# Rebalancing the shared-expert prologue against the tail: two more chunks ahead of the routed loop, one-hots all on the Vector engine, new pacing for combine, gathers and weight conversion

A Trainium2 kernel in raw Bass, reviewed for correctness before it was run.

## The reference

~~~python
import numpy as np
import jax
import jax.numpy as jnp
def _softmax(x, axis=-1):
    return jax.nn.softmax(x, axis=axis)
def _gelu(x):
    return jax.nn.gelu(x, approximate=True)
def _silu(x):
    return jax.nn.silu(x)
def _sigmoid(x):
    return jax.nn.sigmoid(x)
def _layernorm(x, axis=-1, eps=1e-05):
    m = jnp.mean(x, axis=axis, keepdims=True)
    v = jnp.var(x, axis=axis, keepdims=True)
    return (x - m) / jnp.sqrt(v + eps)
def _scatter_add(tgt, idx, src, axis=0):
    return tgt.at[idx].add(src)
def _segment_sum(src, seg, n):
    return jax.ops.segment_sum(src, seg, n)
kernel_name = 'mk_xattn_ffn_d1_seqx_r2_09bacb'
def setup_inputs(seed: int=0):
    np.random.seed(seed)
    _w = jnp.asarray
    def _rec_inputs():
        import jax
        import jax.numpy as jnp
        _rk = jax.random.key(seed)
        x = 7.22e-05 + 1 * jax.random.normal(jax.random.fold_in(_rk, 1), (2, 2048, 512), jnp.float32)
        _lenS = 2048 - jax.random.randint(jax.random.fold_in(_rk, 7), (2,), 0, max(1, 2048 // 4) + 1, jnp.int32)
        _lenS2 = 128 - jax.random.randint(jax.random.fold_in(_rk, 8), (2,), 0, max(1, 128 // 4) + 1, jnp.int32)
        _ctx_1024P = jax.random.normal(jax.random.fold_in(_rk, 11), (2, 16, 512), jnp.float32)
        _ctx_1024c = jax.random.dirichlet(jax.random.fold_in(_rk, 511), 0.3 * jnp.ones((16,), jnp.float32), (2, 128))
        _ctx_1024t = jnp.einsum('bsk,bkd->bsd', _ctx_1024c, _ctx_1024P)
        _ctx_1024t = _ctx_1024t * jax.lax.rsqrt(jnp.mean(jnp.square(_ctx_1024t)) + 1e-12) * 0.953939
        ctx_1024 = 4.13588e-05 + 0.999923 * (_ctx_1024t + 0.3 * jax.random.normal(jax.random.fold_in(_rk, 611), (2, 128, 512), jnp.float32))
        return (x, ctx_1024)
    x, ctx_1024 = _rec_inputs()
    def _L0_xattn_setup():
        import math
        import jax, jax.numpy as jnp
        import numpy as np
        H = 16
        D_MODEL = 512
        DK = D_MODEL // H
        K_FACTOR = 2
        def _time_delay_agg_inference(v, corr):
            B, _, _, L = v.shape
            top_k = min(int(K_FACTOR * math.log(L)), L)
            mean_value = jnp.mean(corr, axis=(1, 2))
            weights, delay = jax.lax.top_k(mean_value, top_k)
            tmp_corr = jax.nn.softmax(weights, axis=-1)
            idx = (delay[:, :, None] + jnp.arange(L)) % L
            gathered = jnp.take_along_axis(v[:, None], idx[:, :, None, None, :], axis=-1)
            return jnp.einsum('bk,bkhdl->bhdl', tmp_corr, gathered)
        key = jax.random.key(seed)
        ks = jax.random.split(key, 11)
        B, L, D = (4, 1024, D_MODEL)
        s = 1.0 / math.sqrt(D)
        return {'queries': jax.random.normal(ks[0], (B, L, D), jnp.float32), 'keys': jax.random.normal(ks[1], (B, L, D), jnp.float32), 'values': jax.random.normal(ks[2], (B, L, D), jnp.float32), 'Wq': jax.random.normal(ks[3], (D, H * DK), jnp.float32) * s, 'bq': jnp.zeros((H * DK,), jnp.float32), 'Wk': jax.random.normal(ks[4], (D, H * DK), jnp.float32) * s, 'bk': jnp.zeros((H * DK,), jnp.float32), 'Wv': jax.random.normal(ks[5], (D, H * DK), jnp.float32) * s, 'bv': jnp.zeros((H * DK,), jnp.float32), 'Wo': jax.random.normal(ks[6], (H * DK, D), jnp.float32) * s, 'bo': jnp.zeros((D,), jnp.float32)}
    _L0_xattn_all = _L0_xattn_setup()
    _L0_xattn_in = {k: v for k, v in _L0_xattn_all.items() if k in ('Wq', 'bq', 'Wk', 'bk', 'Wv', 'bv', 'Wo', 'bo')}
    del _L0_xattn_all
    def _L0_ffn_setup():
        import jax, jax.numpy as jnp
        import numpy as np
        E = 16
        G = 4
        EPG = E // G
        K = 4
        TOPK_GROUP = 2
        PER_GROUP_K = K // TOPK_GROUP
        def _route(xf, router_w, correction_bias):
            S = xf.shape[0]
            logits = xf @ router_w.T
            scores = jax.nn.sigmoid(logits)
            sb = scores + correction_bias
            grp_top = jax.lax.top_k(sb.reshape(S, G, EPG), PER_GROUP_K)[0]
            group_scores = grp_top.sum(axis=-1)
            _, group_idx = jax.lax.top_k(group_scores, TOPK_GROUP)
            group_mask = jnp.zeros((S, G), sb.dtype).at[jnp.arange(S)[:, None], group_idx].set(1.0)
            score_mask = jnp.broadcast_to(group_mask[:, :, None], (S, G, EPG)).reshape(S, E)
            masked = jnp.where(score_mask > 0, sb, -jnp.inf)
            _, topk_idx = jax.lax.top_k(masked, K)
            w = jnp.take_along_axis(scores, topk_idx, axis=1)
            w = w / (w.sum(axis=-1, keepdims=True) + 1e-20)
            return (topk_idx, w, scores)
        key = jax.random.key(seed)
        ks = jax.random.split(key, 9)
        B, T, C, H, HS = (2, 512, 512, 128, 1024)
        std = 0.02
        return {'x': jax.random.normal(ks[0], (B, T, C), jnp.float32), 'router_w': jax.random.normal(ks[1], (E, C), jnp.float32) * std, 'correction_bias': jnp.zeros((E,), jnp.float32), 'gate_w': jax.random.normal(ks[2], (E, C, H), jnp.float32) * std, 'up_w': jax.random.normal(ks[3], (E, C, H), jnp.float32) * std, 'down_w': jax.random.normal(ks[4], (E, H, C), jnp.float32) * std, 'shared_gate_w': jax.random.normal(ks[5], (HS, C), jnp.float32) * std, 'shared_up_w': jax.random.normal(ks[6], (HS, C), jnp.float32) * std, 'shared_down_w': jax.random.normal(ks[7], (C, HS), jnp.float32) * std}
    _L0_ffn_all = _L0_ffn_setup()
    _L0_ffn_in = {k: v for k, v in _L0_ffn_all.items() if k in ('router_w', 'correction_bias', 'gate_w', 'up_w', 'down_w', 'shared_gate_w', 'shared_up_w', 'shared_down_w')}
    del _L0_ffn_all
    return {'x': x, 'ctx_1024': ctx_1024, 'L0_xattn_Wq': _L0_xattn_in['Wq'], 'L0_xattn_bq': _L0_xattn_in['bq'], 'L0_xattn_Wk': _L0_xattn_in['Wk'], 'L0_xattn_bk': _L0_xattn_in['bk'], 'L0_xattn_Wv': _L0_xattn_in['Wv'], 'L0_xattn_bv': _L0_xattn_in['bv'], 'L0_xattn_Wo': _L0_xattn_in['Wo'], 'L0_xattn_bo': _L0_xattn_in['bo'], 'L0_ffn_router_w': _L0_ffn_in['router_w'], 'L0_ffn_correction_bias': _L0_ffn_in['correction_bias'], 'L0_ffn_gate_w': _L0_ffn_in['gate_w'], 'L0_ffn_up_w': _L0_ffn_in['up_w'], 'L0_ffn_down_w': _L0_ffn_in['down_w'], 'L0_ffn_shared_gate_w': _L0_ffn_in['shared_gate_w'], 'L0_ffn_shared_up_w': _L0_ffn_in['shared_up_w'], 'L0_ffn_shared_down_w': _L0_ffn_in['shared_down_w']}
def reference(x, ctx_1024, L0_xattn_Wq, L0_xattn_bq, L0_xattn_Wk, L0_xattn_bk, L0_xattn_Wv, L0_xattn_bv, L0_xattn_Wo, L0_xattn_bo, L0_ffn_router_w, L0_ffn_correction_bias, L0_ffn_gate_w, L0_ffn_up_w, L0_ffn_down_w, L0_ffn_shared_gate_w, L0_ffn_shared_up_w, L0_ffn_shared_down_w):
    import jax
    import jax.numpy as jnp
    def _L0_xattn_ref(queries, keys, values, Wq, bq, Wk, bk, Wv, bv, Wo, bo):
        import math
        import jax, jax.numpy as jnp
        import numpy as np
        H = 16
        D_MODEL = 512
        DK = D_MODEL // H
        K_FACTOR = 2
        def _time_delay_agg_inference(v, corr):
            B, _, _, L = v.shape
            top_k = min(int(K_FACTOR * math.log(L)), L)
            mean_value = jnp.mean(corr, axis=(1, 2))
            weights, delay = jax.lax.top_k(mean_value, top_k)
            tmp_corr = jax.nn.softmax(weights, axis=-1)
            idx = (delay[:, :, None] + jnp.arange(L)) % L
            gathered = jnp.take_along_axis(v[:, None], idx[:, :, None, None, :], axis=-1)
            return jnp.einsum('bk,bkhdl->bhdl', tmp_corr, gathered)
        B, Lq, _ = queries.shape
        Lk = keys.shape[1]
        q = (queries @ Wq + bq).reshape(B, Lq, H, DK)
        k = (keys @ Wk + bk).reshape(B, Lk, H, DK)
        v = (values @ Wv + bv).reshape(B, Lk, H, DK)
        if Lq > Lk:
            pad = ((0, 0), (0, Lq - Lk), (0, 0), (0, 0))
            k = jnp.pad(k, pad)
            v = jnp.pad(v, pad)
        else:
            k = k[:, :Lq]
            v = v[:, :Lq]
        qt = jnp.transpose(q, (0, 2, 3, 1))
        kt = jnp.transpose(k, (0, 2, 3, 1))
        vt = jnp.transpose(v, (0, 2, 3, 1))
        qf = jnp.fft.rfft(qt)
        kf = jnp.fft.rfft(kt)
        c = qf.real * kf.real + 1j * -(qf.imag * kf.imag)
        corr = jnp.fft.irfft(c, n=Lq).astype(qt.dtype)
        agg = _time_delay_agg_inference(vt, corr)
        out = jnp.transpose(agg, (0, 3, 1, 2)).reshape(B, Lq, H * DK)
        return out @ Wo + bo
    def _L0_ffn_ref(x, router_w, correction_bias, gate_w, up_w, down_w, shared_gate_w, shared_up_w, shared_down_w):
        import jax, jax.numpy as jnp
        import numpy as np
        E = 16
        G = 4
        EPG = E // G
        K = 4
        TOPK_GROUP = 2
        PER_GROUP_K = K // TOPK_GROUP
        def _route(xf, router_w, correction_bias):
            S = xf.shape[0]
            logits = xf @ router_w.T
            scores = jax.nn.sigmoid(logits)
            sb = scores + correction_bias
            grp_top = jax.lax.top_k(sb.reshape(S, G, EPG), PER_GROUP_K)[0]
            group_scores = grp_top.sum(axis=-1)
            _, group_idx = jax.lax.top_k(group_scores, TOPK_GROUP)
            group_mask = jnp.zeros((S, G), sb.dtype).at[jnp.arange(S)[:, None], group_idx].set(1.0)
            score_mask = jnp.broadcast_to(group_mask[:, :, None], (S, G, EPG)).reshape(S, E)
            masked = jnp.where(score_mask > 0, sb, -jnp.inf)
            _, topk_idx = jax.lax.top_k(masked, K)
            w = jnp.take_along_axis(scores, topk_idx, axis=1)
            w = w / (w.sum(axis=-1, keepdims=True) + 1e-20)
            return (topk_idx, w, scores)
        B, T, C = x.shape
        S = B * T
        xf = x.reshape(S, C)
        sg = xf @ shared_gate_w.T
        su = xf @ shared_up_w.T
        shared_out = jax.nn.silu(sg) * su @ shared_down_w.T
        topk_idx, w, _scores = _route(xf, router_w, correction_bias)
        combine = jnp.zeros((S, E), xf.dtype).at[jnp.arange(S)[:, None], topk_idx].add(w)
        g = jnp.einsum('sc,ech->esh', xf, gate_w)
        u = jnp.einsum('sc,ech->esh', xf, up_w)
        h = jax.nn.silu(g) * u
        hw = h * combine.T[:, :, None]
        routed = jnp.einsum('esh,ehc->sc', hw, down_w)
        return (shared_out + routed).reshape(B, T, C)
    x = x + _L0_xattn_ref(_layernorm(x, axis=-1), ctx_1024, ctx_1024, L0_xattn_Wq, L0_xattn_bq, L0_xattn_Wk, L0_xattn_bk, L0_xattn_Wv, L0_xattn_bv, L0_xattn_Wo, L0_xattn_bo)
    x = x + _L0_ffn_ref(_layernorm(x, axis=-1), L0_ffn_router_w, L0_ffn_correction_bias, L0_ffn_gate_w, L0_ffn_up_w, L0_ffn_down_w, L0_ffn_shared_gate_w, L0_ffn_shared_up_w, L0_ffn_shared_down_w)
    return x
_drawn_inputs = setup_inputs
def setup_inputs(seed=0):
    import zlib
    import numpy as np
    out = dict(_drawn_inputs(seed))
    spreads = {'L0_xattn_bq': (0.0, 0.8),
     'L0_xattn_bk': (0.0, 0.344),
     'L0_xattn_bv': (0.0, 0.775),
     'L0_xattn_bo': (0.0, 0.1),
     'L0_ffn_correction_bias': (0.0, 0.741)}
    factors = {'L0_ffn_router_w': 5.891,
     'L0_ffn_gate_w': 4.701,
     'L0_ffn_up_w': 4.613,
     'L0_ffn_down_w': 4.617}
    for name, (base, spread) in spreads.items():
        noise = np.random.default_rng([zlib.crc32(name.encode()), seed]).standard_normal(out[name].shape)
        drawn = base * np.exp(spread * noise) if base else spread * noise
        out[name] = jnp.asarray(drawn.astype(out[name].dtype))
    for name, factor in factors.items():
        out[name] = (out[name] * factor).astype(out[name].dtype)
    return out
~~~

## The kernel before

This version passed the check below.

Parts that the change does not touch are left out, as marked.

~~~python
from contextlib import ExitStack
import numpy as np
import concourse.bass as bass
from concourse import mybir
F32 = mybir.dt.float32
F16 = mybir.dt.float16
ALU = mybir.AluOpType
ACT = mybir.ActivationFunctionType
AX_X = mybir.AxisListType.X
P = 128
B, L, D = 2, 2048, 512
M = 128
TOP_K = int(2 * np.log(L))
E, H = 16, 128
GROUPS, PER_GROUP, TOP_GROUPS, TOP_E = 4, 4, 2, 4
HS = 1024
SH = HS // H
KC = D // P
S = B * L
T = S // P
TB = 4
NB = S // (P * TB)
BLK = P * TB
NA = L // P
PTW = M + L + M
EARLY = L - BLK
STEPS = (((0, L // 2), (L // 2, EARLY)), ((0, EARLY),))
EPS = 1e-5
WS = 64.0
NP = S * TOP_E
BLOCKS = (NP + E * (P - 1)) // P
COLUMNS = BLOCKS + BLOCKS % 2
UNROLLED = 8
LOOPED = BLOCKS // UNROLLED - 1
WITH = 2
AHEAD = 36
CUT = AHEAD // SH
HALF = NB // B
ORDER = (0, 2, 1, 3)
TURN_AT = (0, 2, 1, 3)
CW = 16
ATTEND = {1: 2, 3: 3, 5: 4, 7: 5, 9: 6, 11: 7}
NORM = {0: 1, **{g + 2: n for g, n in ATTEND.items()}}
THIRD_AHEAD = (3, 5)
ROUTE = {2: 1, **{g + 4: n for g, n in ATTEND.items()}}
CONVERT = {15: 1, **{g: 1 for g in range(17, 24)}, **{g: 1 for g in (24, 25, 26, 28, 29, 31, 33, 34)}}
PLACES = 22
HOT = {26 + n: (TB * n, TB * n + TB) for n in range(8)}
BLOCKS_BY_POOL = 2
LOW_BEHIND = {25: (8, 9), 26: (10,), 28: (11,), 29: (12,), 31: (13,), 33: (14, 15)}
LAST = range(AHEAD, S // BLK * SH)
OLD = (0, 5, 5, 6)
OLD_IN = {0: (0, 1), 1: (2, 3), 4: (4, 5), 6: (6, 7), 10: (8, 9), 11: (10, 11), 18: (12, 13), 19: (14, 15)}
X1_IN = {-1: (20, 21), 0: (22, 23), 7: (24, 25), 8: (26, 27), 15: (28, 29), 16: (30, 31)}
TURN_IN = {6: (5, 6, 7, 9), 7: (12, 13, 14, 17)}
PARTS_AT = (0, 5, 6, 5, 4, 4, 5, 6, 5, 4, 4, 5, 6, 5, 4, 4, 5, 6, 5, 4, 4, 5, 6, 5, 4, 4, 5, 3)
RING = 4
PACE = (5, 8)
SUM_AT = {(0, 0, 10): 1, (0, 0, 11): 2, **{(0, 1, n): i + 3 for i, n in enumerate((0, 1, 3, 4, 6, 7, 9, 10))},
          (1, 0, 11): 0, **{(1, 1, n): n + 11 for n in range(NA - 11)}}
WEIGHTS = {1: (3, 4), 2: (5,), 4: (6,), 5: (7,)}
WARM = 4
ID_MID = S / 2.0
ROUND = 12582912.0
GONE = -3.0e38
C_ID, C_ONES, C_J0, C_J1, C_IS, C_T = 0, 128, 132, 260, 388, 516
C_END = C_T + NA * P
R_EXP, R_BLK, R_TRI = 0, E, E + COLUMNS
R_END = R_TRI + P
def constants():
    c = np.zeros((P, C_END), np.float32)
    eye = np.eye(P, dtype=np.float32)
    c[:, C_ID:C_ID + P] = eye
    c[:, C_ONES:C_ONES + 4] = [1, 1, 1, -1]
    c[0, C_J0] = 1
    c[:, C_J1:C_J1 + P][1:, 1:] = eye[1:, 1:][::-1]
# ... lines 77 to 100 left out
def build(nc, x, ctxT, wk, wqT, wv, wo, biases, bo, cb, routerT, gu_w, dn_w, const, const_r, out):
    with ExitStack() as ctx:
        def sem(name):
            return ctx.enter_context(nc.semaphore(name))
        KB = 1024
        R1, R2, R3 = 48 * KB, 96 * KB, 65280
        arena = ctx.enter_context(nc.sbuf_tensor("arena", [P, (R1 + R2 + R3) // 4], F32))
# ... lines 108 to 165 left out
        top8_e = view(o + 91 * KB, [T, 8])
        picked = [view(o + 92 * KB + KB * i, [T * E], F16) for i in range(TOP_E)]
        hot_row = [view(o2 + KB * i, [TOP_E, P], F16) for i in range(4)]
        hot_blk = [view(o2 + 4 * KB + 2 * COLUMNS * TOP_E * i, [TOP_E, COLUMNS], F16) for i in range(3)]
        hot_blk.append(view(o1 + 8 * KB, [TOP_E, COLUMNS], F16))
        xgT = view(o3, [2, 2 * KC, P], F16)
        xd = [xg[:, 3, :], view(o1 + 4 * KB, [2 * D], F16)]
# ... lines 173 to 175 left out
        r_hb, r_hT = view(o3 + 10 * KB, [2, 2, H], F16), view(o3 + 11 * KB, [2, 2, P], F16)
        ybuf = [view(o + 8 * KB * r, [TOP_E, D]) for r in range(RING)]
        old = [view(o + 8 * KB * (RING + k), [TB, D]) for k in range(CUT)]
        xt_end = view(o + 88 * KB, [2 * KC, BLK], F16)
        x1_end = {CUT: x1b, **{k: view(o + 8 * KB * (RING + k - 1), [TB, D]) for k in range(CUT + 1, NB)}}
        o4 = o3 + 12 * KB
        small = view(o4, [(R1 + R2 + R3 - o4) // 4])
# ... lines 183 to 212 left out
        even_w = little(2 * NA)
        pair_slot, pair_w, pair_blk = little(NP // P), little(NP // P), little(NP // P)
        meanT, masked, weights = pair_slot, pair_blk, pair_w
        cand, chosen_l = little(CW), little(CW + 1)
        row_of = little(NP // P, I32)
# ... lines 218 to 224 left out
        weights16 = little(2 * P, F16).rearrange("p (v n) -> p v n", v=2)
        places16 = little(COLUMNS, F16)
        token_id = little(T)
        token_now = little(8, I32)
        load_e, nblk, first_a, first_b, last_blk = (early[:, E * i:E * i + E] for i in range(5))
        bank = [ctx.enter_context(nc.psum_tensor(f"bank{i}", [P, 512], F32)) for i in range(8)]
        bank16 = [bk[:, :].bitcast(F16) for bk in bank]
        pt_dram = nc.dram_tensor("pt_dram", [B, P, PTW], F32)
        g_dram = nc.dram_tensor("g_dram", [B, 2, M + L], F16)
        xr_dram = nc.dram_tensor("xr_dram", [S, 2 * D], F16)
        x1_dram = nc.dram_tensor("x1_dram", [S, D], F32)
        x1s_dram = nc.dram_tensor("x1s_dram", [CUT, P, TB, D], F32)
        y_dram = nc.dram_tensor("y_dram", [BLOCKS * P, D], F32)
# ... lines 238 to 249 left out
        def item(d, i):
# ... lines 251 to 253 left out
            return d.rearrange("a p t n -> (a p) t n")
        def skewed(b, start, pitch, first, end):
            return bass.AP(pt_dram, b * P * PTW + start + first, [[pitch, P], [1, end - first]])
        s_const, s_tables, s_kw2 = sem("identity_in"), sem("tables_in"), sem("wk_in_2")
        s_kw, s_qw, s_vw, s_ow = (sem(n) for n in ("wk_in", "wq_in", "wv_in", "wo_in"))
# ... lines 259 to 279 left out
        s_mv, s_rstd = sem("moments_ready"), sem("rstd_ready")
        s_xn0, s_hi0, s_lo0 = sem("block0_xn2_ready"), sem("block0_hi_ready"), sem("block0_lo_ready")
        s_var2, s_std2, s_xn2 = sem("var2_ready"), sem("std2_ready"), sem("xn2_ready")
        s_hi, s_lo = sem("xn2_hi_ready"), sem("xn2_lo_ready")
        s_tp2 = sem("xn2_turned")
        s_lg, s_lgs, s_lgl = sem("logits_done"), sem("logits_saved"), sem("low_logits_saved")
        s_x1w = sem("x1_written")
        s_xrw = [sem("xr_written0"), sem("xr_written1")]
        s_stage = [sem(f"stage_in{i}") for i in range(4)]
        s_stage_r = [sem("routed_stage_in0"), sem("routed_stage_in1")]
        s_whi, s_wlo = sem("shared_w_hi"), sem("shared_w_lo")
        s_wrd_r = sem("routed_w_read")
        s_whi_r, s_wlo_r = sem("routed_w_hi"), sem("routed_w_lo")
        s_rt = sem("router_split")
        s_sig, s_chosen, s_rank = sem("scores_ready"), sem("chosen_ready"), sem("ranks_done")
        s_sofar = sem("chosen_so_far_ready")
        s_expert, s_picked = sem("block_experts_ready"), sem("picked_used")
        s_hot, s_hot_used, s_tok = sem("one_hot_ready"), sem("one_hot_used"), sem("tokens_ready")
        s_hot_p = sem("one_hot_ready_by_pool")
        s_token_now = sem("tokens_copied")
        s_ids = sem("token_ids_ready")
        s_dve = sem("dve_step")
        s_xt, s_x1i = sem("xt_in"), sem("x1_in")
        s_r0, s_r0a, s_r0d = sem("rows0_turned"), sem("rows0_saved_by_act"), sem("rows0_saved_by_dve")
        s_xq = {k: sem(f"xt_quarters_in{k}") for k in TURN_IN}
        s_sg, s_su, s_ss, s_sh32 = sem("shared_gate"), sem("shared_up"), sem("shared_silu"), sem("shared_h32")
        s_shh, s_shl, s_sd = sem("shared_h_hi"), sem("shared_h_lo"), sem("shared_down")
        s_x1s, s_x1sw = sem("x1s_ready"), sem("x1s_written")
        s_xg = [sem(f"rows_gathered{r}") for r in range(3)]
        s_xd, s_dt = ([sem(f"fourth_rows_{n}{h}") for h in range(2)] for n in ("gathered", "turned"))
        s_tx, s_txe = sem("rows_turned"), sem("turned_rows_saved")
        s_rg, s_rs, s_rh = sem("routed_gate_up"), sem("routed_silu"), sem("routed_h32")
        s_ht, s_hte = sem("routed_h_turned"), sem("routed_h_turned_saved")
        s_rhh, s_rhl = sem("routed_h_hi"), sem("routed_h_lo")
        s_rd, s_ye = sem("routed_down"), sem("y_saved")
        s_yw = [sem(f"y_written{r}") for r in range(4)]
        s_yg = [sem(f"y_gathered{r}") for r in range(RING)]
        s_old = [sem(f"x1s_in{k}") for k in range(CUT)]
        s_x1e = [sem(f"x1_in_late{k}") for k in range(NB - CUT - 1)]
        s_ylast = [sem(f"last_y_gathered{e}") for e in range(TOP_E)]
        s_cmb = sem("result_added")
        s_out = sem("out_written")
        turns = []
        for k, olds in enumerate(OLD):
            turns += [(CUT + k, (CUT + k) * TB + t) for t in range(TB)]
            turns += [(CUT + k, m) for m in range(sum(OLD[:k]), sum(OLD[:k + 1]))]
        of_block = [[n for n, (k, m) in enumerate(turns) if k == CUT + b] for b in range(len(OLD))]
        def result(m):
            return old[m // TB][:, m % TB, :] if m < CUT * TB else x1_end[m // TB][:, m % TB, :]
        block = ctx.enter_context(nc.Block())
        PARTS = ((0, 0), (0, 1), (1, 0))
        GATE_UP = ((0, 1), (6, 7))
        BANKS_FREE = (2, 0, 3, 1)
        FIRST_G = (3, 4, 5, 6)
# ... lines 334 to 346 left out
        def _(sp):
# ... lines 348 to 421 left out
            def x1s_out(k):
                sp.wait_ge(s_x1s, TB * (k + 1))
                sp.dma_start(x1s_dram[k], x1b).then_inc(s_x1sw, 16)
            def routed_weights(n, j):
# ... lines 426 to 515 left out
            turn_fourth(0, 0)
            sp.wait_ge(s_sd, AHEAD)
            turn_fourth(1, 1)
            for s in range(BLOCKS):
# ... lines 520 to 522 left out
            sp.wait_ge(s_rd, BLOCKS)
            sp.wait_ge(s_x1sw, 16 * CUT)
            def old_in(k, t):
                sp.dma_start(old[k][:, t, :], x1s_dram[k][:, t, :]).then_inc(s_old[k], 16)
            def x1_late_in(k, t):
                sp.dma_start(x1_end[k][:, t, :], x1_rows[k][:, t, :]).then_inc(s_x1e[k - CUT - 1], 16)
            def result_out(m):
                sp.dma_start(out_tiles[m], result(m)).then_inc(s_out, 16)
            def own_out(k):
                for t in range(TB):
                    sp.wait_ge(s_x1s, TB * (k + 1) + t + 1)
                    result_out(k * TB + t)
            def loads(n):
                for t in OLD_IN.get(n, ()):
                    old_in(t // TB, t % TB)
                for t in X1_IN.get(n, ()):
# ... lines 539 to 545 left out
            for n, (k, m) in enumerate(turns):
                sp.wait_ge(s_cmb, TOP_E * (n + 1))
                if m < CUT * TB:
                    result_out(m)
                loads(n)
                if k > CUT and n == of_block[k - CUT][2]:
                    own_out(k - 1)
            own_out(NB - 1)
            sp.wait_ge(s_out, 16 * T)
        @block.tensor
        def _(pe):
# ... lines 557 to 580 left out
            SUMS = (bank[6][:, 0:2 * NA], bank[4][:, 0:2 * NA])
# ... lines 582 to 767 left out
            def shared_down(g):
                c = g % SH
                pe.wait_ge(s_shl, g + 1)
                if c == 0:
                    pe.wait_ge(s_x1s, g // SH * TB)
                for t in range(TB):
                    for n, (hv, wp) in enumerate(PARTS):
                        last = mm(bank[2 + t][:, :], s_hb[:, g % 2, hv, t * P:t * P + P], (dn_hi_s, dn_lo_s)[wp][:, c, :],
                                  start=(c == 0 and n == 0), stop=((c == SH - 1 or g == AHEAD - 1) and n == 2))
                last.then_inc(s_sd, 1)
            def places():
                pe.wait_ge(s_sofar, 1)
                mm(bank[6][:, :], tri16, chosen, start=True, stop=False)
                mm(bank[6][:, :], ones16, before_tile[:, 0:T * E], start=False, stop=True)
                mm(bank[7][:, 0:E], ones16, so_far[:, (T - 1) * E:T * E], start=True, stop=True).then_inc(s_rank, 1)
            def tokens(tiles):
                for t in range(*tiles):
                    pe.wait_ge(s_hot, t + 1)
                    pe.wait_ge(s_hot_p, t + 1)
                    for i in range(TOP_E):
                        last = mm(bank[6][:, 0:COLUMNS], hot_row[t % 4][:, i, :], hot_blk[t % 4][:, i, :],
                                  start=(t == i == 0), stop=(t == T - 1 and i == TOP_E - 1))
                    last.then_inc(s_hot_used, 1)
            def next_attention(n, t):
                if t == 0:
                    pe.wait_ge(s_st[n % 2], 16 * (n // 2 + 1))
                pe.wait_ge(s_x1, n * TB + t)
                attention(n, t, 6)
            for g in range(AHEAD):
                k, c = g // SH, g % SH
                if c == 0 and k:
                    pe.wait_ge(s_xt, 16 * k)
                if g < SH:
                    pe.wait_ge(s_wlo, g + 1)
                if g in ATTEND:
                    next_attention(ATTEND[g], 0)
                if g - 1 in ATTEND:
# ... lines 805 to 825 left out
                if g:
                    shared_down(g - 1)
                if g - 1 in HOT:
                    tokens(HOT[g - 1])
                if g == 1:
                    mean_correlation(1)
# ... lines 832 to 859 left out
            def gate_up(s, e):
# ... lines 861 to 869 left out
                if s in (2, 3):
                    pe.wait_ge(s_x1s, CUT * TB + BANKS_FREE.index(s - 2) + 1)
                for n, (xv, wp, kc) in enumerate((xv, wp, kc) for xv, wp in PARTS for kc in range(KC)):
                    last = mm(gate_up_bank(s, s)[:, 0:2 * H], rows[:, xv * KC + kc, :],
# ... lines 874 to 876 left out
            def turn_h(s):
# ... lines 878 to 881 left out
                else:
                    pe.wait_ge(s_x1s, CUT * TB + BANKS_FREE.index(2 + j) + 1)
                for v in range(2):
                    last = turn(bank16[4 + j][:, v * P:v * P + P], r_hb[:, j, v, :], id16)
# ... lines 886 to 896 left out
            pe.wait_ge(s_wlo_r, E)
            pe.wait_ge(s_ss, AHEAD)
            turn_rows(0)
            pe.wait_ge(s_sh32, AHEAD)
            turn_rows(1)
            pe.wait_ge(s_expert, 1)
            of = {s: e for s, e in enumerate(experts(0))}
            gate_up(0, of[0])
            shared_down(AHEAD - 1)
            for s in range(BLOCKS + 1):
                if s + 2 < BLOCKS and (s + 2) % 4 != 3:
# ... lines 908 to 930 left out
            def down_at(n):
                k, c = n // SH, n % SH
                pe.wait_ge(s_shl, n + 1)
                first = c == 0 or n == LAST[0]
                if c == 0:
                    pe.wait_ge(s_x1s, (k + 1) * TB)
                for t in range(TB):
                    for m, (hv, wp) in enumerate(PARTS):
                        last = mm(bank[2 + t][:, :], s_hb[:, n % 2, hv, t * P:t * P + P], (dn_hi_s, dn_lo_s)[wp][:, c, :],
                                  start=(first and m == 0), stop=(c == SH - 1 and m == 2))
                    if t == TB - 1 or n == LAST[-1]:
                        last.then_inc(s_sd, 1)
# ... lines 943 to 951 left out
        def _(act):
            A = nc.scalar.activation
# ... lines 954 to 1186 left out
        def _(dve):
            link = Links(dve, s_dve)
            V = nc.vector
# ... lines 1190 to 1213 left out
            def best_of_all(b):
# ... lines 1215 to 1223 left out
                link.start(V.memset(best[0:1, TOP_K:16], GONE))
                V.tensor_scalar(negmax[0:1, :], best[0:1, 0:1], -1.0, None, ALU.mult).then_inc(s_best, 1)
                link.wait()
                link.start(V.tensor_scalar(l3[:, :, CW:CW + 1], best[0:1, 0:1].unsqueeze(1).broadcast_to([1, NA, 1]),
# ... lines 1228 to 1261 left out
            def normalise(q):
                m, r = mv8[q], rstd8[q]
                dve.wait_ge(s_std, q + 1)
                link.done(V.reciprocal(r, std8[q]))
                V.scalar_tensor_tensor(nmr8[q], m[:, :, 0], -1.0, r, ALU.mult, ALU.mult).then_inc(s_nmr, 1)
                for t in (0, 1):
                    if q:
                        dve.wait_ge(s_tp, (q - 1) * TB + TURN_AT[t] + 1)
                    V.tensor_scalar(xn[:, t, :], x_sb[:, q * TB + t, :], m[:, t, 0:1], r[:, t:t + 1],
                                    ALU.subtract, ALU.mult).then_inc(s_xn, 1)
            V.memset(zeros, 0.0).then_inc(s_warm, 1)
            for q in range(HALF):
# ... lines 1274 to 1281 left out
            link.done(V.tensor_scalar(rt_hi, r3, WS, None, ALU.mult))
            V.scalar_tensor_tensor(rt_lo, r3, WS, rt_hi, ALU.mult, ALU.subtract).then_inc(s_rt, 1)
            V.tensor_copy(id16, c_sb[:, C_ID:C_ID + P]).then_inc(s_rt, 1)
            V.tensor_copy(tri16, cr_sb[:, R_TRI:R_TRI + P])
# ... lines 1286 to 1303 left out
            def x1_tile(n, t, b):
# ... lines 1305 to 1307 left out
                dve.wait_ge(s_xbo, m + 1)
                V.scalar_tensor_tensor(xr, bank[b][:, :], inv_b[:, n // HALF:n // HALF + 1], xr, ALU.mult, ALU.add
                                       ).then_inc(s_x1, 1)
                settled(dve)
# ... lines 1312 to 1320 left out
            def second_normalise(n):
# ... lines 1322 to 1332 left out
                for t in range(TB):
                    V.tensor_scalar(dst[:, t, :], x_sb[:, n * TB + t, :], mv[:, t, 0:1], rstd[:, t:t + 1],
                                    ALU.subtract, ALU.mult).then_inc(s_done, 1)
            def save_rows(s, n, p):
                j = on_tensor(n) % 2
# ... lines 1338 to 1341 left out
            def shared_chunk(g):
                dve.wait_ge(s_ss, g + 1)
                dve.wait_ge(s_su, g + 1)
                if g:
                    dve.wait_ge(s_shh, g)
                    dve.wait_ge(s_shl, g)
                V.scalar_tensor_tensor(s_h, bank[1][:, :], 1.0 / WS, s_silu, ALU.mult, ALU.mult).then_inc(s_sh32, 1)
                if g == AHEAD - 1:
                    save_rows(0, 0, 0)
                if g in THIRD_AHEAD:
# ... lines 1352 to 1360 left out
            def shared_sum(k, order=range(TB)):
                dve.wait_ge(s_sd, min(SH * (k + 1), AHEAD))
                dve.wait_ge(s_x1i, 16 * (k + 1))
                for t in order:
                    V.scalar_tensor_tensor(x1b[:, t, :], bank[2 + t][:, :], 1.0 / WS, x1b[:, t, :], ALU.mult, ALU.add
                                           ).then_inc(s_x1s, 1)
            def shared_weights_lo(n):
                j = stage_of(n)
                dve.wait_ge(s_whi, n + 1)
                if n == 4:
                    dve.wait_ge(s_wlo, 4)
                V.scalar_tensor_tensor(gu_lo_s[:, n, :], stage_gu[j], WS, gu_hi_s[:, n, :], ALU.mult, ALU.subtract)
                V.scalar_tensor_tensor(dn_lo_s[:, n, :], stage_dn[j], WS, dn_hi_s[:, n, :], ALU.mult, ALU.subtract
                                       ).then_inc(s_wlo, 1)
            invert_total(0)
# ... lines 1376 to 1469 left out
            for d in range(1, GROUPS):
# ... lines 1471 to 1473 left out
                link.done(V.tensor_tensor(rank[:, :, 0:n], rank[:, :, 0:n], beats[:, :, 0:n], ALU.subtract))
            link.done(V.tensor_scalar(m2, m2, float(TOP_GROUPS) - 0.5, 1.0e30, ALU.is_gt, ALU.mult))
            by_group = biased.rearrange("p (g a) -> p g a", a=PER_GROUP)
            link.done(V.tensor_tensor(by_group, by_group, m2.unsqueeze(2).broadcast_to([P, G4, PER_GROUP]), ALU.subtract))
# ... lines 1478 to 1489 left out
            expert = cr_sb[:, R_EXP:R_EXP + E].unsqueeze(1).broadcast_to([P, T, E])
            for i in range(TOP_E):
                link.start(V.tensor_tensor(tiles(picked[i]), expert, top8_e[:, :, i:i + 1].broadcast_to([P, T, E]),
                                           ALU.is_equal))
            chunk(20)
            link.wait()
# ... lines 1496 to 1504 left out
            counted_with(so_far, so_far_b, 2)
            w3 = pair_w.rearrange("p (i t) -> p i t", i=TOP_E)
            for i in range(TOP_E):
                link.done(V.tensor_tensor(tmp, picked[i], scores, ALU.mult))
                link.done(V.tensor_reduce(w3[:, i, :], tiles(tmp), AX_X, ALU.add))
                if i in (0, 2):
                    chunk(21 + i // 2)
                if i == 0:
                    counted_with(so_far_b, so_far, 4)
                    counted_with(so_far, so_far_b, 8)
                    counted_with(so_far_b, so_far, 16)
                    V.engine_nop().then_inc(s_sofar, 1)
            link.done(V.tensor_reduce(tmp[:, 0:T], pair_w.rearrange("p (i t) -> p t i", i=TOP_E), AX_X, ALU.add))
            link.done(V.tensor_scalar(tmp[:, 0:T], tmp[:, 0:T], 1e-20, None, ALU.add))
            link.done(V.reciprocal(tmp[:, T:2 * T], tmp[:, 0:T]))
            link.done(V.tensor_tensor(w3, w3, tmp[:, T:2 * T].unsqueeze(1).broadcast_to([P, TOP_E, T]), ALU.mult))
            chunk(23)
            dve.wait_ge(s_rank, 1)
            def whole(v, src, low):
                link.done(V.tensor_scalar(v, src, 1.0 / P, low, ALU.mult, ALU.add))
                link.done(V.tensor_scalar(v, v, ROUND, ROUND, ALU.add, ALU.subtract))
            link.done(V.tensor_copy(load_e, bank[7][:, 0:E]))
            whole(nblk, load_e, (P - 1.0) / P - 0.5 + 0.5 / P)
            link.done(V.tensor_copy(first_a, nblk))
            src, dst = first_a, first_b
            for d in (1, 2, 4, 8):
                link.start(V.tensor_copy(dst[:, 0:d], src[:, 0:d]))
                link.done(V.tensor_tensor(dst[:, d:E], src[:, d:E], src[:, 0:E - d], ALU.add))
                src, dst = dst, src
            link.done(V.tensor_copy(last_blk, src))
            link.done(V.tensor_tensor(first_b, last_blk, nblk, ALU.subtract))
            link.done(V.tensor_scalar(first_b, first_b, float(P), None, ALU.mult))
            link.done(V.tensor_tensor(tiles(slot), bank[6][:, :].rearrange("p (t e) -> p t e", e=E),
                                      first_b.unsqueeze(1).broadcast_to([P, T, E]), ALU.add))
            chunk(24)
            sl3 = pair_slot.rearrange("p (i t) -> p i t", i=TOP_E)
            for i in range(TOP_E):
                link.done(V.tensor_tensor(tmp, picked[i], slot, ALU.mult))
                link.done(V.tensor_reduce(sl3[:, i, :], tiles(tmp), AX_X, ALU.add))
            V.engine_nop().then_inc(s_picked, 1)
            chunk(25)
            whole(pair_blk, pair_slot, -0.5 + 0.5 / P)
            V.engine_nop().then_inc(s_picked, 1)
            link.start(V.tensor_copy(row_of, pair_slot))
            link.done(V.scalar_tensor_tensor(pair_row, pair_blk, -float(P), pair_slot, ALU.mult, ALU.add))
            row3 = pair_row.rearrange("p (i t) -> p i t", i=TOP_E)
            def one_hots(t):
                q = t % 4
                if t >= 4:
                    dve.wait_ge(s_hot_used, t - 3)
                V.tensor_tensor(hot_row[q], places16[:, 0:P].unsqueeze(1).broadcast_to([P, TOP_E, P]),
                                row3[:, :, t:t + 1].broadcast_to([P, TOP_E, P]), ALU.is_equal)
                for e in range(TOP_E - BLOCKS_BY_POOL):
                    last = V.tensor_scalar(hot_blk[q][:, e, :], places16, pair_blk[:, t + e * T:t + e * T + 1],
                                           token_id[:, t:t + 1], ALU.is_equal, ALU.mult)
                last.then_inc(s_hot, 1)
            one_hots(0)
            for g, of_chunk in HOT.items():
                chunk(g)
                for t in range(max(of_chunk[0], 1), of_chunk[1]):
                    one_hots(t)
            chunk(AHEAD - 2)
            dve.wait_ge(s_hot_used, T)
            V.tensor_scalar(token_of, bank[6][:, 0:COLUMNS], ID_MID, None, ALU.add).then_inc(s_tok, 1)
            link.done(V.memset(counted, 0.0))
            for e in range(E - 1):
                link.done(V.scalar_tensor_tensor(counted, cr_sb[:, R_BLK:R_BLK + COLUMNS], last_blk[:, e:e + 1],
                                                 counted, ALU.is_ge, ALU.add))
            link.start(V.memset(blocks_e[:, COLUMNS:COLUMNS + 8], 0))
            link.done(V.tensor_copy(blocks_e[:, 0:COLUMNS], counted))
            V.engine_nop().then_inc(s_expert, 1)
            chunk(AHEAD - 1)
            def hidden(s, n):
                j = n % 2
                dve.wait_ge(s_rs, s + 1)
                if not isinstance(s, int) or s >= 2:
                    dve.wait_ge(s_rhh, s - 1)
                    dve.wait_ge(s_rhl, s - 1)
                V.scalar_tensor_tensor(r_h[:, j, :], gate_up_bank(s, n)[:, H:2 * H], 1.0 / WS, r_silu[:, j, :], ALU.mult, ALU.mult
                                       ).then_inc(s_rh, 1)
                dve.wait_ge(s_rhh, s + 1)
# ... lines 1586 to 1594 left out
            hidden(0, 0)
            shared_sum(CUT, BANKS_FREE[0:2])
            save_rows(2, 2, 2)
            hidden(1, 1)
            shared_sum(CUT, BANKS_FREE[2:3])
            save_h(0, 0)
            shared_sum(CUT, BANKS_FREE[3:4])
            for s in range(1, UNROLLED):
                if (s + 2) % 4 != 3:
                    save_rows(s + 2, s + 2, on_tensor(s + 2))
                hidden(s + 1, s + 1)
                save_h(s, s)
            with dve.Fori(1, LOOPED + 1) as i:
                for n in range(UNROLLED):
                    if (n + 2) % 4 != 3:
                        save_rows(UNROLLED * i + n + 2, n + 2, 6 * i + on_tensor(n + 2))
                    hidden(UNROLLED * i + n + 1, n + 1)
                    save_h(UNROLLED * i + n, n)
            for s in range(UNROLLED * (LOOPED + 1), BLOCKS):
                if s + 2 < BLOCKS and (s + 2) % 4 != 3:
                    save_rows(s + 2, s + 2, on_tensor(s + 2))
                if s == BLOCKS - 2:
                    save_h(s, s)
                    hidden(s + 1, s + 1)
                    continue
                if s + 1 < BLOCKS:
                    hidden(s + 1, s + 1)
                save_h(s, s)
            def combine(p):
                n, e = p // TOP_E, p % TOP_E
                k, m = turns[n]
                if n == len(turns) - 1:
                    dve.wait_ge(s_ylast[e], 16)
                elif e == 0:
                    dve.wait_ge(s_yg[n % RING], 16 * TOP_E * (n // RING + 1))
                if e == 0:
                    if m < CUT * TB:
                        dve.wait_ge(s_old[m // TB], 16 * TB)
                    elif k == CUT:
                        dve.wait_ge(s_x1s, TB * (CUT + 1))
                    else:
                        dve.wait_ge(s_x1e[k - CUT - 1], 16 * TB)
                else:
                    dve.wait_ge(s_cmb, p)
                acc, w = result(m), pair_w[:, m + e * T:m + e * T + 1]
                V.scalar_tensor_tensor(acc, ybuf[n % RING][:, e, :], w, acc, ALU.mult, ALU.add).then_inc(s_cmb, 1)
            def hidden_at(n, between):
                dve.wait_ge(s_ss, n + 1)
                dve.wait_ge(s_su, n + 1)
                dve.wait_ge(s_shh, n)
                dve.wait_ge(s_shl, n)
                V.scalar_tensor_tensor(s_h, bank[GATE_UP[n % 2][1]][:, :], 1.0 / WS, s_silu, ALU.mult, ALU.mult
                                       ).then_inc(s_sh32, 1)
                for p in between:
                    combine(p)
                dve.wait_ge(s_shh, n + 1)
                V.tensor_tensor(s_hb[:, n % 2, 1, :], s_h, s_hb[:, n % 2, 0, :], ALU.subtract).then_inc(s_shl, 1)
            def sum_at(k):
                dve.wait_ge(s_cmb, TOP_E * (of_block[k - CUT][TB - 1] + 1))
                if k < NB - 1:
                    dve.wait_ge(s_sd, SH * (k + 1))
                for t in range(TB):
                    if k == NB - 1:
                        dve.wait_ge(s_sd, SH * NB + t)
                    acc = x1_end[k][:, t, :]
                    V.scalar_tensor_tensor(acc, bank[2 + t][:, :], 1.0 / WS, acc, ALU.mult, ALU.add).then_inc(s_x1s, 1)
            for n in LAST:
                k, c = n // SH, n % SH
                at = n - LAST[0]
                parts = range(sum(PARTS_AT[:at]), sum(PARTS_AT[:at + 1]))
                ahead = 0 if c == 0 else 1
                hidden_at(n, parts[:ahead])
                if c == 0:
                    sum_at(k - 1)
                for p in parts[ahead:]:
                    combine(p)
            sum_at(NB - 1)
        @block.gpsimd
        def _(pool):
# ... lines 1674 to 1708 left out
            pool.wait_ge(s_wlo, 2)
            shared_weights_in(3)
            pool.wait_ge(s_pt, NB)
            pool.wait_ge(s_sk2[1], 48)
            for n in range(4, 6):
                shared_weights_in(n)
            pool.wait_ge(s_shl, 1)
            second_norm_lo(1, 1)
            for n in range(6, SH):
                pool.wait_ge(s_wlo, n - 1)
                shared_weights_in(n)
            for n in range(2, NB):
                second_norm_lo(n, n % 2)
            def routed_weights_lo(n, j):
                pool.wait_ge(s_whi_r, n + 1)
                pool.tensor_tensor(only(gu_lo_r, n), stage_r[j][:, 0:2 * D], only(gu_hi_r, n), ALU.subtract)
                pool.tensor_tensor(only(dn_lo_r, n), stage_r[j][:, 2 * D:3 * D], only(dn_hi_r, n), ALU.subtract
                                   ).then_inc(s_wlo_r, 1)
            def block_hots(t):
                if t >= 4:
                    pool.wait_ge(s_hot_used, t - 3)
                for e in range(TOP_E - BLOCKS_BY_POOL, TOP_E):
                    last = pool.tensor_scalar(hot_blk[t % 4][:, e, :], places16, pair_blk[:, t + e * T:t + e * T + 1],
                                              token_id[:, t:t + 1], ALU.is_equal, ALU.mult)
                last.then_inc(s_hot_p, 1)
            with pool.Fori(0, E // 4) as i:
                for j in range(2):
                    routed_weights_lo(2 * i + j, j)
            pool.wait_ge(s_picked, 1)
            for g in range(25, AHEAD):
                if g in HOT:
                    pool.wait_ge(s_picked, 2)
                    for t in range(*HOT[g]):
                        block_hots(t)
                for n in LOW_BEHIND.get(g, ()):
                    routed_weights_lo(n, n % 2)
            pool.wait_ge(s_tok, 1)
            def copy_tokens(s, r):
                pool.tensor_copy(token_now[:, r:r + 1], token_of[:, bass.ds(s, 1)]).then_inc(s_token_now, 1)
            def gather(s, r, at, dst, done, following):
                pool.wait_ge(s_token_now, at + 1)
                if following is not None:
                    copy_tokens(following, (r + 1) % 8)
                pool.indirect_dma_start(
                    out=dst, out_offset=None, in_=xr_dram[:, :],
                    in_offset=bass.IndirectOffsetOnAxis(ap=token_now[:, r:r + 1], axis=0)).then_inc(done, 16)
            IN_EIGHT = (3, 0, 1, 2, 7, 4, 5, 6)
            order = [s for g in range(0, BLOCKS, 4) for s in (g + 3, g, g + 1, g + 2) if s < BLOCKS]
            def gather_known(at):
                s = order[at]
                if s % 4 == 3:
                    dst, done = xd[s // 4 % 2], s_xd[s // 4 % 2]
                    if s == 7:
                        pool.wait_ge(s_sd, AHEAD)
                    if s > 7:
                        pool.wait_ge(s_dt[s // 4 % 2], 16 * (s // 8))
# ... lines 1765 to 1770 left out
            for at in range(UNROLLED):
                gather_known(at)
            with pool.Fori(1, LOOPED + 1) as i:
                for r, n in enumerate(IN_EIGHT):
                    if n % 4 == 3:
# ... lines 1776 to 1787 left out
            def at_pace(i):
                group = i * PACE[0] // PACE[1]
                n, part = LAST[0] + group // 3, group % 3
                if part == 0:
# ... lines 1792 to 1796 left out
            for n, (k, m) in enumerate(turns):
                if n >= RING:
                    pool.wait_ge(s_cmb, TOP_E * (n - RING + 1))
                for e in range(TOP_E):
                    at_pace(n * TOP_E + e)
                    pool.indirect_dma_start(
                        out=ybuf[n % RING][:, e, :], out_offset=None, in_=y_dram[:, :],
                        in_offset=bass.IndirectOffsetOnAxis(ap=row_of[:, e * T + m:e * T + m + 1], axis=0)
                    ).then_inc(s_ylast[e] if n == len(turns) - 1 else s_yg[n % RING], 16)
def kernel(x, ctx_1024, L0_xattn_Wq, L0_xattn_bq, L0_xattn_Wk, L0_xattn_bk, L0_xattn_Wv, L0_xattn_bv,
           L0_xattn_Wo, L0_xattn_bo, L0_ffn_router_w, L0_ffn_correction_bias, L0_ffn_gate_w, L0_ffn_up_w,
           L0_ffn_down_w, L0_ffn_shared_gate_w, L0_ffn_shared_up_w, L0_ffn_shared_down_w):
    import concourse.bacc as bacc
    from concourse.bass_utils import run_bass_kernel_spmd
    def chunks(w):
# ... lines 1812 to 1839 left out
    args = {n: nc.dram_tensor(f"in_{n}", a.shape, F32, kind="ExternalInput").ap() for n, a in arrays.items()}
    out = nc.dram_tensor("out", (S, D), F32, kind="ExternalOutput").ap()
# ... lines 1842 to 1845 left out
~~~

## The change

The change runs 38 of the 64 shared-expert chunks before the routed loop instead of 36, so the tail that overlaps the final gathers and combines has 26 chunks. The token one-hots move entirely to the Vector engine and spread over ten chunks, which frees GpSimd to make the routed low weights in two short loops. `PARTS_AT` and `PACE` are refitted to the shorter tail. Block 4's last shared sum now falls after six combine steps instead of sixteen, so the waits around it are expressed through `DONE_AT_CUT`.

~~~diff
--- before.py
+++ after.py
@@ -32,9 +32,9 @@
 COLUMNS = BLOCKS + BLOCKS % 2
 UNROLLED = 8
 LOOPED = BLOCKS // UNROLLED - 1
 WITH = 2
-AHEAD = 36
+AHEAD = 38
 CUT = AHEAD // SH
 HALF = NB // B
 ORDER = (0, 2, 1, 3)
 TURN_AT = (0, 2, 1, 3)
@@ -42,21 +42,19 @@
 ATTEND = {1: 2, 3: 3, 5: 4, 7: 5, 9: 6, 11: 7}
 NORM = {0: 1, **{g + 2: n for g, n in ATTEND.items()}}
 THIRD_AHEAD = (3, 5)
 ROUTE = {2: 1, **{g + 4: n for g, n in ATTEND.items()}}
-CONVERT = {15: 1, **{g: 1 for g in range(17, 24)}, **{g: 1 for g in (24, 25, 26, 28, 29, 31, 33, 34)}}
+CONVERT = {15: 1, **{g: 1 for g in range(17, 24)}, **{g: 1 for g in (24, 26, 27, 29, 30, 32, 34, 36)}}
 PLACES = 22
-HOT = {26 + n: (TB * n, TB * n + TB) for n in range(8)}
-BLOCKS_BY_POOL = 2
-LOW_BEHIND = {25: (8, 9), 26: (10,), 28: (11,), 29: (12,), 31: (13,), 33: (14, 15)}
+HOT = {26: (0, 3), 27: (3, 6), 28: (6, 9), 29: (9, 13), 30: (13, 16), 31: (16, 19), 32: (19, 22), 33: (22, 26), 34: (26, 29), 35: (29, 32)}
 LAST = range(AHEAD, S // BLK * SH)
 OLD = (0, 5, 5, 6)
 OLD_IN = {0: (0, 1), 1: (2, 3), 4: (4, 5), 6: (6, 7), 10: (8, 9), 11: (10, 11), 18: (12, 13), 19: (14, 15)}
 X1_IN = {-1: (20, 21), 0: (22, 23), 7: (24, 25), 8: (26, 27), 15: (28, 29), 16: (30, 31)}
 TURN_IN = {6: (5, 6, 7, 9), 7: (12, 13, 14, 17)}
-PARTS_AT = (0, 5, 6, 5, 4, 4, 5, 6, 5, 4, 4, 5, 6, 5, 4, 4, 5, 6, 5, 4, 4, 5, 6, 5, 4, 4, 5, 3)
+PARTS_AT = (0, 6, 6, 4, 5, 6, 5, 4, 6, 6, 4, 6, 6, 4, 5, 6, 5, 4, 6, 6, 4, 6, 6, 4, 5, 3)
 RING = 4
-PACE = (5, 8)
+PACE = (15, 26)
 SUM_AT = {(0, 0, 10): 1, (0, 0, 11): 2, **{(0, 1, n): i + 3 for i, n in enumerate((0, 1, 3, 4, 6, 7, 9, 10))},
           (1, 0, 11): 0, **{(1, 1, n): n + 11 for n in range(NA - 11)}}
 WEIGHTS = {1: (3, 4), 2: (5,), 4: (6,), 5: (7,)}
 WARM = 4
@@ -294,9 +292,8 @@
         s_sig, s_chosen, s_rank = sem("scores_ready"), sem("chosen_ready"), sem("ranks_done")
         s_sofar = sem("chosen_so_far_ready")
         s_expert, s_picked = sem("block_experts_ready"), sem("picked_used")
         s_hot, s_hot_used, s_tok = sem("one_hot_ready"), sem("one_hot_used"), sem("tokens_ready")
-        s_hot_p = sem("one_hot_ready_by_pool")
         s_token_now = sem("tokens_copied")
         s_ids = sem("token_ids_ready")
         s_dve = sem("dve_step")
         s_xt, s_x1i = sem("xt_in"), sem("x1_in")
@@ -782,9 +779,8 @@
                 mm(bank[7][:, 0:E], ones16, so_far[:, (T - 1) * E:T * E], start=True, stop=True).then_inc(s_rank, 1)
             def tokens(tiles):
                 for t in range(*tiles):
                     pe.wait_ge(s_hot, t + 1)
-                    pe.wait_ge(s_hot_p, t + 1)
                     for i in range(TOP_E):
                         last = mm(bank[6][:, 0:COLUMNS], hot_row[t % 4][:, i, :], hot_blk[t % 4][:, i, :],
                                   start=(t == i == 0), stop=(t == T - 1 and i == TOP_E - 1))
                     last.then_inc(s_hot_used, 1)
@@ -1543,9 +1539,8 @@
                 link.done(V.tensor_reduce(sl3[:, i, :], tiles(tmp), AX_X, ALU.add))
             V.engine_nop().then_inc(s_picked, 1)
             chunk(25)
             whole(pair_blk, pair_slot, -0.5 + 0.5 / P)
-            V.engine_nop().then_inc(s_picked, 1)
             link.start(V.tensor_copy(row_of, pair_slot))
             link.done(V.scalar_tensor_tensor(pair_row, pair_blk, -float(P), pair_slot, ALU.mult, ALU.add))
             row3 = pair_row.rearrange("p (i t) -> p i t", i=TOP_E)
             def one_hots(t):
@@ -1553,9 +1548,9 @@
                 if t >= 4:
                     dve.wait_ge(s_hot_used, t - 3)
                 V.tensor_tensor(hot_row[q], places16[:, 0:P].unsqueeze(1).broadcast_to([P, TOP_E, P]),
                                 row3[:, :, t:t + 1].broadcast_to([P, TOP_E, P]), ALU.is_equal)
-                for e in range(TOP_E - BLOCKS_BY_POOL):
+                for e in range(TOP_E):
                     last = V.tensor_scalar(hot_blk[q][:, e, :], places16, pair_blk[:, t + e * T:t + e * T + 1],
                                            token_id[:, t:t + 1], ALU.is_equal, ALU.mult)
                 last.then_inc(s_hot, 1)
             one_hots(0)
@@ -1619,8 +1614,9 @@
                     continue
                 if s + 1 < BLOCKS:
                     hidden(s + 1, s + 1)
                 save_h(s, s)
+            DONE_AT_CUT = sum(PARTS_AT[:(CUT + 1) * SH - AHEAD])
             def combine(p):
                 n, e = p // TOP_E, p % TOP_E
                 k, m = turns[n]
                 if n == len(turns) - 1:
@@ -1630,9 +1626,9 @@
                 if e == 0:
                     if m < CUT * TB:
                         dve.wait_ge(s_old[m // TB], 16 * TB)
                     elif k == CUT:
-                        dve.wait_ge(s_x1s, TB * (CUT + 1))
+                        dve.wait_ge(s_x1s, TB * (CUT + 1 + (p >= DONE_AT_CUT)))
                     else:
                         dve.wait_ge(s_x1e[k - CUT - 1], 16 * TB)
                 else:
                     dve.wait_ge(s_cmb, p)
@@ -1649,9 +1645,9 @@
                     combine(p)
                 dve.wait_ge(s_shh, n + 1)
                 V.tensor_tensor(s_hb[:, n % 2, 1, :], s_h, s_hb[:, n % 2, 0, :], ALU.subtract).then_inc(s_shl, 1)
             def sum_at(k):
-                dve.wait_ge(s_cmb, TOP_E * (of_block[k - CUT][TB - 1] + 1))
+                dve.wait_ge(s_cmb, DONE_AT_CUT if k == CUT else TOP_E * (of_block[k - CUT][TB - 1] + 1))
                 if k < NB - 1:
                     dve.wait_ge(s_sd, SH * (k + 1))
                 for t in range(TB):
                     if k == NB - 1:
@@ -1723,26 +1719,14 @@
                 pool.wait_ge(s_whi_r, n + 1)
                 pool.tensor_tensor(only(gu_lo_r, n), stage_r[j][:, 0:2 * D], only(gu_hi_r, n), ALU.subtract)
                 pool.tensor_tensor(only(dn_lo_r, n), stage_r[j][:, 2 * D:3 * D], only(dn_hi_r, n), ALU.subtract
                                    ).then_inc(s_wlo_r, 1)
-            def block_hots(t):
-                if t >= 4:
-                    pool.wait_ge(s_hot_used, t - 3)
-                for e in range(TOP_E - BLOCKS_BY_POOL, TOP_E):
-                    last = pool.tensor_scalar(hot_blk[t % 4][:, e, :], places16, pair_blk[:, t + e * T:t + e * T + 1],
-                                              token_id[:, t:t + 1], ALU.is_equal, ALU.mult)
-                last.then_inc(s_hot_p, 1)
-            with pool.Fori(0, E // 4) as i:
-                for j in range(2):
-                    routed_weights_lo(2 * i + j, j)
-            pool.wait_ge(s_picked, 1)
-            for g in range(25, AHEAD):
-                if g in HOT:
-                    pool.wait_ge(s_picked, 2)
-                    for t in range(*HOT[g]):
-                        block_hots(t)
-                for n in LOW_BEHIND.get(g, ()):
-                    routed_weights_lo(n, n % 2)
+            for first in (0, E // 2):
+                if first:
+                    pool.wait_ge(s_picked, 1)
+                with pool.Fori(first // 2, (first + E // 2) // 2) as i:
+                    for j in range(2):
+                        routed_weights_lo(2 * i + j, j)
             pool.wait_ge(s_tok, 1)
             def copy_tokens(s, r):
                 pool.tensor_copy(token_now[:, r:r + 1], token_of[:, bass.ds(s, 1)]).then_inc(s_token_now, 1)
             def gather(s, r, at, dst, done, following):
~~~

## The check

The check is the build for the chip, then a run in the instruction-level simulator with its race detector on. The run must end, and the outputs must be finite and agree with the reference within bounds. The ways it can end:

A. it passes
B. a data race: two accesses to the same memory (SBUF, PSUM or DRAM) that nothing orders, a PSUM bank conflict among them
C. a semaphore race: a wait that different increments can meet, or an increment or clear that is not ordered with a wait and can change what the wait sees
D. deadlock or hang: instructions wait on each other for ever, whether the build finds the cycle, the simulator stops, or the run times out
E. NaN or inf turns up in an output or on the way
F. wrong values: finite, but they differ from the reference by more than the check allows
G. a read of memory that was never written or still holds another tile's data, or an access out of bounds
H. the build refuses the kernel: no space, an operand or instruction that the hardware rules do not allow, or a check of the builder such as low-precision accumulation
I. the chip stops the program with an error

## The review, before the run

**Least trusted: `x1b` around `sum_at(CUT)`.** With `AHEAD = 38`, `LAST` is 38..63, and n = 40 (at = 2) is the first trip with c == 0. `DONE_AT_CUT = sum(PARTS_AT[:2]) = 6`. The old value at this point was 0+5+6+5 = 16, so all four block-4 tiles were fully combined before `sum_at(4)`. Now the sum falls inside tile n = 1, after its e = 0 and e = 1.

The Vector order at n = 40 is as follows:
- `hidden_at(40, [])`.
- `sum_at(4)`, which waits `s_cmb >= 6` and `s_sd >= 40`, then updates `x1b[:, 0..3, :]` and takes `s_x1s` from 20 to 24.
- `combine(6)` through `combine(11)`.

`combine(6)` has n = 1, e = 2, and its accumulator is `result(17) = x1b[:, 1, :]`. `sum_at(4)` rewrote that tile at t = 1. The new wait `dve.wait_ge(s_x1s, TB * (CUT + 1 + (p >= DONE_AT_CUT)))` sits under `if e == 0`, so only p = 8 and p = 12 reach it with the raised value.

For p = 6 the code takes `else: dve.wait_ge(s_cmb, p)`. `combine(5)`, before the sum, already satisfied that wait. No wait between the t = 1 write and this read-modify-write depends on the sum, and no other engine closes a loop back to the Vector engine.

Two sum instructions, t = 2 and t = 3, lie between. The Trainium skill's VectorE page says program order does not make a same-engine read-after-write safe. It also reports that one intervening op removed the staleness on silicon, so the values may come out right. A race detector that goes by semaphores should still report the pair. This kernel consistently puts semaphores on its own Vector dependencies (`Links`, `s_cmb` between combines, `s_x1s` at p = 8).

**Checked and found safe**
- `PARTS_AT` has 26 entries summing to 128 = 32 turns × 4.
- `sum_at(5)` needs `s_cmb` 32 and has 48. `sum_at(6)` needs 68 and has 88. The last sum needs 104 of 128.
- Combine before sum: the wait `s_cmb >= 6` covers parts 0..5.
- `own_out(4)` runs at turn 6 after `s_cmb >= 28`, then `s_x1s` 21..24, so both contributions are in the tile.
- `s_sd`: 38 from `shared_down`, 25 from n = 38..62, 4 from n = 63, total 67. `sum_at(7)` waits 64..67.
- `down_at(40)` waits `s_x1s >= 24`, which `sum_at(4)` provides. `down_at(38)` restarts the banks through `first`.
- `PACE`: gather 127 is in group 73, n = 62. For every turn, the last gather's chunk is no later than its combine's chunk. Same-chunk cases are part 0 or 1 and come after `hidden_at`, as before.
- The `ybuf` ring still waits `s_cmb` before reuse.
- Block 7's transposed input is loaded from turn 12, `s_cmb >= 52`. That point is in n = 48, after the gate and up of chunk 47.
- `HOT` covers 0..31 once, over chunks 26..35. `chunk(36)` and `chunk(37)` follow explicitly. The longest batch is 4 tiles, so `s_hot_used >= t - 3` never asks for a tile of its own batch.
- `hot_blk`: all four e are written before `last.then_inc(s_hot, 1)`, so dropping `s_hot_p` leaves the tensor engine covered.
- GpSimd loops: i = 0..3 gives experts 0..7, and i = 4..7 gives 8..15 behind `s_picked >= 1`. `s_whi_r` still gates each one.
- `CONVERT` still totals 16, every key is below 38, and no expert moves earlier.
- Numerics: only the order of fp32 additions in block 4 changes.

**Open because lines are not shown.** A hidden wait for `s_picked >= 2` would hang, since the second increment is gone; only GpSimd visibly used it. Expert 13's conversion moves from chunk 31 to 32, the first chunk of block 4. That would hang only if the sync queue loads block 4's input behind a stage reuse waiting on that conversion.

Chances: A 20, B 65, C 2, D 8, E 1, F 2, G 1, H 1, I 0.

Forecast: B.

## The result

The version failed with a data race.

~~~text
RaceCondition: Single-core race (core 0)
READ(arena) without proper synchronization with prior op WRITE(arena) which is DVE instruction #1317, but this READ is only synchronized with DVE instructions through #1314.
Prior Instruction I-21026 : DVE TensorScalarPtr out=[dt.float32@arena_set+46112:[[53184, 128], [1, 512]]] in=[dt.float32@bank3_set:[[512, 128], [1, 512]], 0.015625, dt.float32@arena_set+46112:[[53184, 128], [1, 512]]] op0=AluOpType.mult reverse0=False op1=AluOpType.add reverse1=False apply_transpose=False is_tensor_scalar_addr=False is_scalar_tensor_tensor=True is_tensor_tensor_scan=False negate_second_output=False  update:S[x1s_ready]++1
Current Instruction I-21030 : DVE TensorScalarPtr wait:S[result_added]>=6 out=[dt.float32@arena_set+46112:[[53184, 128], [1, 512]]] in=[dt.float32@arena_set+15360:[[53184, 128], [1, 512]], dt.float32@arena_set+52269:[[53184, 128], [1, 1]], dt.float32@arena_set+46112:[[53184, 128], [1, 512]]] op0=AluOpType.mult reverse0=False op1=AluOpType.add reverse1=False apply_transpose=False is_tensor_scalar_addr=False is_scalar_tensor_tensor=True is_tensor_tensor_scan=False negate_second_output=False  update:S[result_added]++1
~~~

## The repair

A later version passed the same check. Against the failing version:

~~~diff
--- before.py
+++ after.py
@@ -1621,23 +1621,25 @@
                 k, m = turns[n]
                 if n == len(turns) - 1:
                     dve.wait_ge(s_ylast[e], 16)
                 elif e == 0:
                     dve.wait_ge(s_yg[n % RING], 16 * TOP_E * (n // RING + 1))
                 if e == 0:
                     if m < CUT * TB:
                         dve.wait_ge(s_old[m // TB], 16 * TB)
                     elif k == CUT:
-                        dve.wait_ge(s_x1s, TB * (CUT + 1 + (p >= DONE_AT_CUT)))
+                        dve.wait_ge(s_x1s, TB * (CUT + 1))
                     else:
                         dve.wait_ge(s_x1e[k - CUT - 1], 16 * TB)
                 else:
                     dve.wait_ge(s_cmb, p)
+                if k == CUT and m >= CUT * TB and p >= DONE_AT_CUT:
+                    dve.wait_ge(s_x1s, TB * (CUT + 2))
                 acc, w = result(m), pair_w[:, m + e * T:m + e * T + 1]
                 V.scalar_tensor_tensor(acc, ybuf[n % RING][:, e, :], w, acc, ALU.mult, ALU.add).then_inc(s_cmb, 1)
             def hidden_at(n, between):
                 dve.wait_ge(s_ss, n + 1)
                 dve.wait_ge(s_su, n + 1)
                 dve.wait_ge(s_shh, n)
                 dve.wait_ge(s_shl, n)
                 V.scalar_tensor_tensor(s_h, bank[GATE_UP[n % 2][1]][:, :], 1.0 / WS, s_silu, ALU.mult, ALU.mult
                                        ).then_inc(s_sh32, 1)
~~~

## Which parts matter

Each of these was run through the same check:

- only the part of the repair at lines 1630 to 1630 (from `dve.wait_ge(s_x1s, TB * (CUT + 1 + (p >= DONE_AT_CUT)))`) of the failing version: failed with a data race, as before
- only the part of the repair at lines 1635 to 1635 (from `acc, w = result(m), pair_w[:, m + e * T:m + e * T + 1]`) of the failing version: passed the check

## Why

**The fault.** Raising `AHEAD` to 38 and refitting `PARTS_AT` moved block 4's last shared sum from after its sixteen combine steps into the middle of them. `DONE_AT_CUT` is `sum(PARTS_AT[:2])` = 0 + 6 = 6. At n = 40 (c == 0) the Vector engine issues `hidden_at(40, ...)`, then `sum_at(4)`, then `combine(6)` onwards.

`sum_at(4)` rewrites `x1b[:, t, :]` from `bank[2 + t]`. Each op increments `s_x1s`, which goes from 20 to 24. `combine(6)` has n = 6 // 4 = 1 and e = 2, so its accumulator is tile 17, `x1b[:, 1, :]`, the tile written by t = 1.

The failing version guards this with `dve.wait_ge(s_x1s, TB * (CUT + 1 + (p >= DONE_AT_CUT)))`, which sits under `if e == 0:`. Only p = 8 and p = 12 ever ask for 24. For p = 6 the branch taken is `dve.wait_ge(s_cmb, p)`, met by `combine(5)`, which came before the sum. The cut falls inside a tile, but the guard runs only at tile starts.

**The message.** The prior write reads `bank3` (2 + 1, so t = 1), multiplies by 0.015625 = 1/64 and updates `x1s_ready`: that is the sum. The current op carries `wait:S[result_added]>=6` and reads and writes the same `arena_set+46112`: that is `combine(6)`. The earlier `shared_sum(CUT, ...)` has the same form but cannot be the writer meant, because p = 0 and p = 4 already waited for `s_x1s` at 20.

The tool's "through #1314" fits too. If each Vector op counts one, sum t = 1 is #1317, sum t = 0 is #1316, the subtraction in `hidden_at(40)` is #1315 and its `s_h` product is #1314. The wait `s_shh >= 41` plausibly covers that product. The lines that raise `s_shh` are left out, so this last step is inferred.

In the kernel before, the parts ahead of this sum added to 0 + 5 + 6 + 5 = 16. No combine after it touched block 4, so no such wait was needed.

**The repair.** The insertion does the work: `if k == CUT and m >= CUT * TB and p >= DONE_AT_CUT:` followed by `dve.wait_ge(s_x1s, TB * (CUT + 2))`. It stands outside the `e == 0` test, so p = 6 waits for 24, that is, for all four sums to complete. `combine(7)` asks for 24 too and follows `combine(6)` through `s_cmb >= 7`. On its own this part passed.

It is a real cure: the wait is on the completion semaphore of the writing op. It cannot block itself, because the four increments come earlier in the same engine's order.

Changing the `e == 0` line back to `TB * (CUT + 1)` has nothing to do with the cure; alone it failed as before. With the insertion present, the larger value there is merely redundant. For `k == CUT` the term `m >= CUT * TB` is always true, because `OLD[0]` is 0 and those four turns are tiles 16 to 19.

**Not settled.** The failing run stopped at the race, so it says nothing about its own output values. That the rest of the change is sound rests on the two runs with the insertion, alone and in the full repair, which passed this check.

## On a chip

Probably little harm, though nothing guarantees it: no chip run is shown. The Trainium skill's page "VectorE: DVE Perf Modes" says that program order does not make a same-engine read-after-write safe, but that one intervening Vector op removed the stale read in its measurements, which were of other dependences. Here the code puts two ops, sums t = 2 and t = 3, between write and read.

## The review in hindsight

The review was right in letter, place and mechanism. The deciding step was to turn the new constant into indices: `DONE_AT_CUT` = 6 is not a multiple of `TOP_E`, so the first combine after the sum is n = 1, e = 2. It then noted that the raised wait "sits under `if e == 0`, so only p = 8 and p = 12 reach it with the raised value". It also asked whether some other wait closes the gap, and found that `s_cmb >= 6` was met by `combine(5)` before the sum.

Its two open points, a hidden wait for a second `s_picked` increment and expert 13's later conversion, were both risks of a hang, and D was given 8. The run with only the inserted wait leaves both changes in place and passed, so neither hangs. Its remark that the race detector would object despite the two ops in between agrees with the tool. That the values may come out right was not tested, since the run stopped at the race.

## What to carry to other kernels

When a refit schedule moves one read-modify-write into the middle of another chain on the same accumulator, work out the first index after the new cut. Check that the wait runs for that very index and not only at the next tile boundary. A wait on the chain's own counter, met by a step from before the cut, does not order the inserted write. On the Vector engine, program order alone does not cover a read of what an earlier Vector op wrote: the checker refused it here, and the Trainium skill's VectorE page says of the chip that program order does not make such a read safe.
